# A change to a kernel

A Trainium2 kernel in Tile. Each change is traced through the code before it is run; then its result is given, and at the end why.

## The inputs

From the reference program:

~~~python
kernel_name = 'mk_gnn_ffn_d1_gnn_r8_df4d04'
~~~

The reference program's inputs, by name, type and shape:

~~~text
x: float32 [12500, 256]
src: int32 [200000]
dst: int32 [200000]
L0_gnn_W1: float32 [256, 256]
L0_gnn_b1: float32 [256]
L0_gnn_W2: float32 [256, 256]
L0_gnn_b2: float32 [256]
L0_gnn_W3: float32 [256, 256]
L0_gnn_b3: float32 [256]
L0_ffn_W_gat: float32 [256, 16]
L0_ffn_att_src: float32 [4, 4]
L0_ffn_att_dst: float32 [4, 4]
L0_ffn_b_gat: float32 [16]
L0_ffn_ln_gamma: float32 [16]
L0_ffn_ln_beta: float32 [16]
L0_ffn_W1: float32 [4, 256, 512]
L0_ffn_b1: float32 [4, 512]
L0_ffn_W2: float32 [4, 512, 256]
L0_ffn_b2: float32 [4, 256]
L0_ffn_edge_index: int32 [2, 131072]
~~~

## The kernel

This version passes the check below. Parts that the changes do not touch are left out, as marked.

~~~python
from contextlib import ExitStack
import concourse.bass as bass
import concourse.tile as tile
from concourse import mybir
from concourse._compat import with_exitstack
F32 = mybir.dt.float32
BF16 = mybir.dt.bfloat16
I32 = mybir.dt.int32
AF = mybir.ActivationFunctionType
OP = mybir.AluOpType
AX = mybir.AxisListType
DVE = mybir.EngineType.DVE
PE = mybir.EngineType.PE
DRAM = bass.MemoryType.DRAM
PSUM = bass.MemoryType.PSUM
P = 128
D = 256
LN_EPS = 1e-5
# ... lines 19 to 25 stand in the diff
ROW_GROUP = 7
IN_RANGE = "a node tile's number, which this kernel clamps to the last tile"
NODE_BITS = 14
NODE_MASK = (1 << NODE_BITS) - 1
KEY_BIT = 1 << 29
TG16 = 16
def n_chunks(n_edges, n_tiles):
    return (n_edges + n_tiles * (P - 1)) // P
def row_bcast(ap, n):
    return bass.AP(tensor=ap.tensor, offset=ap.offset, ap=[[0, P], [1, n]])
# ... lines 36 to 39 left out
def drain(steps):
    for _ in steps:
        pass
@with_exitstack
def gnn_ffn_kernel(
# ... lines 45 to 59 left out
    ln_gamma,
    ln_beta,
# ... lines 62 to 65 left out
    edge_index,
    out,
):
    nc = tc.nc
    N = x.shape[0]
    NT = (N + P - 1) // P
# ... lines 72 to 78 stand in the diff
        return (EA * (min(N, (t + 1) * P) - t * P) + N * P - 1) // (N * P) + 1
    caps = [share(t) for t in range(NT)]
    CAP = caps[0]
    def row_len(n):
        k = 1
        while k * P < n:
            k *= 2
        return k
    LA, LB = row_len(EA), row_len(EB)
    const = ctx.enter_context(tc.tile_pool(name="const", bufs=1))
    dram = ctx.enter_context(tc.tile_pool(name="dram", bufs=1, space=DRAM))
    diff = const.tile([P, P], F32, name="diff")
    nc.gpsimd.iota(diff, pattern=[[1, P]], base=0, channel_multiplier=-1,
                   allow_small_or_imprecise_dtypes=True)
# ... lines 93 to 98 stand in the diff
    pcol_i = const.tile([P, 1], I32, name="pcol_i")
    nc.gpsimd.iota(pcol_i, pattern=[[1, 1]], base=0, channel_multiplier=1)
    ident = const.tile([P, P], F32, name="ident")
    nc.vector.tensor_scalar(ident, diff, 0.0, None, op0=OP.is_equal)
    upto = const.tile([P, P], F32, name="upto")
    nc.vector.tensor_scalar(upto, diff, 0.0, None, op0=OP.is_ge)
    follow = const.tile([P, P], F32, name="follow")
    nc.vector.tensor_scalar(follow, diff, -1.0, None, op0=OP.is_equal)
    ones = const.tile([P, P], F32, name="ones")
    nc.vector.memset(ones, 1.0)
    bound = const.tile([P, 2], I32, name="bound")
    nc.gpsimd.iota(bound, pattern=[[1, 2]], base=0, channel_multiplier=1)
    nc.vector.tensor_scalar(bound, bound, 7 + NODE_BITS, KEY_BIT, op0=OP.logical_shift_left,
                            op1=OP.bitwise_or)
    bound_f = bound.bitcast(F32)
    signs = const.tile([P, 8], F32, name="signs")
    sign_i = const.tile([P, 8], I32, name="sign_i")
    for i in range(7):
        nc.vector.tensor_scalar(sign_i[:, i : i + 1], pcol_i, 1 << i, None, op0=OP.bitwise_and)
    nc.vector.memset(sign_i[:, 7:8], 0)
    nc.vector.tensor_copy(signs, sign_i)
    nc.vector.tensor_scalar(signs, signs, 0.0, 2.0, op0=OP.is_equal, op1=OP.mult)
# ... lines 121 to 131 stand in the diff
        return dram.tile([n_edges + P * tail], F32, name=tag + "keys"), tail
    def load_keys(pool, tag, s_ap, d_ap, n_edges, shifted=False):
        C, few = divmod(n_edges, P)
        def pair(name, a, n, eng):
            t = pool.tile([P, C], I32, name=tag + name)
            eng.dma_start(t, a[0 : P * C].rearrange("(p c) -> p c", c=C))
            if not few:
                return t, None
            u = pool.tile([P, 1], I32, name=tag + name + "1")
            nc.vector.memset(u, NODE_MASK)
            eng.dma_start(u[: n - P * C], a[P * C : n][:, None])
            return t, u
        d_i = pair("d_i", d_ap, n_edges, nc.sync)
        s_i = pair("s_i", s_ap, n_edges, nc.scalar)
        n_falls = None
        if shifted:
            assert few > 1
            n_i = pair("n_i", d_ap[1:n_edges], n_edges - 1, nc.scalar)
            n_falls = prep.tile([P, 2], F32, name="n_falls")
            for j in range(2):
                nc.vector.scalar_tensor_tensor(n_i[j], d_i[j], 0, n_i[j], op0=OP.add,
                                               op1=OP.is_gt, accum_out=n_falls[:, j : j + 1])
        for d, e in zip(d_i, s_i):
            if d is not None:
                nc.vector.tensor_scalar(d, d, NODE_BITS, KEY_BIT, op0=OP.logical_shift_left,
                                        op1=OP.bitwise_or)
                nc.vector.tensor_tensor(d, d, e, op=OP.bitwise_or)
        return d_i, n_falls
    def put_keys(keys, key, n_edges):
        C, few = divmod(n_edges, P)
# ... lines 162 to 168 stand in the diff
                av = a.rearrange("p (q s r) -> p q s r", s=2, r=j)
                bv = b.rearrange("p (q s r) -> p q s r", s=2, r=j)
                lo, hi = av[:, :, 0, :], av[:, :, 1, :]
                nc.vector.tensor_tensor(bv[:, :, 0, :], lo, hi, op=OP.min)
                nc.vector.tensor_tensor(bv[:, :, 1, :], lo, hi, op=OP.max)
                return
            q = k // (2 * j)
            av = a.rearrange("p (n d q s r) -> p n d q s r", d=2, q=q, s=2, r=j)
            bv = b.rearrange("p (n d q s r) -> p n d q s r", d=2, q=q, s=2, r=j)
            for d in range(2):
                lo, hi = av[:, :, d, :, 0, :], av[:, :, d, :, 1, :]
                nc.vector.tensor_tensor(bv[:, :, d, :, d, :], lo, hi, op=OP.min)
                nc.vector.tensor_tensor(bv[:, :, d, :, 1 - d, :], lo, hi, op=OP.max)
        def turned(a, b, sign):
            for c in range(0, blocks, 4):
                n = min(4, blocks - c)
                ps = psum.tile([P, 4 * P], F32, name="sort_ps")
                for i in range(n):
                    s = slice((c + i) * P, (c + i + 1) * P)
                    nc.tensor.transpose(ps[:, i * P : (i + 1) * P], a[:, s], ident)
                w = slice(c * P, (c + n) * P)
                if sign is None:
# ... lines 191 to 196 stand in the diff
            while j:
                stage(cur, nxt, k, j, False)
                cur, nxt = nxt, cur
                yield
                j //= 2
            k *= 2
        for level in range(8):
            sign = signs[:, level : level + 1]
            if level == 0:
                nc.vector.tensor_scalar(nxt, cur, sign, None, op0=OP.mult)
                cur, nxt = nxt, cur
            else:
# ... lines 209 to 212 left out
                while j:
                    stage(cur, nxt, 1 << level, j, level == 7)
                    cur, nxt = nxt, cur
# ... lines 216 to 218 left out
                cur, nxt = nxt, cur
# ... lines 220 to 227 left out
    def starts(pool, psum, tag, keys, length):
        rows = keys[0 : P * length].rearrange("(p c) -> p c", c=length)
        first = pool.tile([P, 1], F32, name=tag + "first")
        nc.scalar.dma_start(first, rows[:, 0:1])
        ps = psum.tile([P, P], F32, name="list_ps")
        nc.tensor.transpose(ps, first.to_broadcast([P, P]), ident)
        junk = pool.tile([P, P], F32, name=tag + "junk")
        r = pool.tile([P, 4], F32, name=tag + "r")
        nc.vector.tensor_scalar(junk, ps, bound_f[:, 0:1], None, op0=OP.is_lt, op1=OP.add,
                                accum_out=r[:, 0:1])
        nc.vector.tensor_scalar(r[:, 1:2], r[:, 0:1], -1.0, 0.0, op0=OP.add, op1=OP.max)
        r_i = pool.tile([P, 1], I32, name=tag + "r_i")
        nc.vector.tensor_copy(r_i, r[:, 1:2])
        row = pool.tile([P, length], F32, name=tag + "row")
        nc.gpsimd.indirect_dma_start(
            out=row, out_offset=None, in_=rows,
            in_offset=bass.IndirectOffsetOnAxis(ap=r_i[:, 0:1], axis=0))
        below = pool.tile([P, length], BF16, name=tag + "below")
        nc.vector.tensor_scalar(below, row, bound_f[:, 0:1], None, op0=OP.is_lt, op1=OP.add,
                                accum_out=r[:, 2:3])
        start = pool.tile([P, 1], F32, name=tag + "start")
        nc.vector.scalar_tensor_tensor(start, r[:, 1:2], float(length), r[:, 2:3], op0=OP.mult,
                                       op1=OP.add)
        return start
# ... lines 252 to 256 left out
    def chunk_list(pool, psum, tag, keys, n_edges, start, begin, n_list, emit):
        ps = psum.tile([P, P], F32, name="list_ps")
# ... lines 259 to 265 left out
        nc.vector.tensor_scalar(real, pcol, float(NT), None, op0=OP.is_lt)
# ... lines 267 to 271 left out
        two = pool.tile([P, 2], F32, name=tag + "two")
# ... lines 273 to 278 left out
        for c in range(0, n_list, P):
# ... lines 280 to 288 left out
            at = pool.tile([P, 4], F32, name=tag + "at")
# ... lines 290 to 295 left out
            edges = pool.tile([P, P], F32, name=tag + "edges", bufs=2)
# ... lines 297 to 301 left out
    def moments(pool, rows, n, mv, rstd):
        for i in range(n):
            six = pool.tile([P, 6], F32, name="six")
            nc.vector.bn_stats(six, rows[:, i, :])
            nc.vector.bn_aggr(mv[:, i, :], six)
        nc.vector.tensor_scalar(rstd, mv[:, :n, 1], LN_EPS, None, op0=OP.add)
        nc.scalar.activation(rstd, rstd, AF.Sqrt)
        nc.vector.reciprocal(rstd, rstd)
    def load_x(t, g0, g1):
        if g1 * P > N:
            nc.vector.memset(t[:, : g1 - g0], 0.0)
        whole = min(g1, N // P)
        if whole > g0:
            nc.sync.dma_start(t[:, : whole - g0],
                              x[g0 * P : whole * P].rearrange("(t p) d -> p t d", p=P))
# ... lines 317 to 325 stand in the diff
    n_ov = const.tile([1, 2], I32, name="n_ov")
    nodes_cm = tc.tile_pool(name="nodes", bufs=1)
    nodes = nodes_cm.__enter__()
    a_src = nodes.tile([P, CAP, NTP], I32, name="a_src_l")
# ... lines 330 to 336 stand in the diff
    xn = xn_cm.__enter__().tile([P, NT, D], F32, name="xn")
    pre = ExitStack()
    prep = pre.enter_context(tc.tile_pool(name="prep", bufs=1))
    lps = pre.enter_context(tc.tile_pool(name="lps", bufs=2, space=PSUM))
    with tc.tile_pool(name="keysA", bufs=1) as pool:
# ... lines 342 to 351 stand in the diff
        nc.tensor.matmul(ps[:1, :1], n_falls[:, j : j + 1], ones[:, 0:1], start=(j == 0),
                         stop=(j == 1))
    falls_i = prep.tile([1, 1], I32, name="falls_i")
    nc.vector.tensor_copy(falls_i, ps[:1, :1])
    unsorted = nc.values_load(falls_i[0:1, 0:1], min_val=0, max_val=EA,
                              skip_runtime_bounds_check_because="a count of edges")
    with tc.If(unsorted > 0):
        with tc.tile_pool(name="sortA", bufs=1) as pool, tc.tile_pool(
            name="sortA_ps", bufs=2, space=PSUM
        ) as sps:
            one = pool.tile([P, LA], F32, name="a_one")
            two = pool.tile([P, LA], F32, name="a_two")
            rows = keys_a[0 : P * LA].rearrange("(p c) -> p c", p=P)
# ... lines 365 to 377 left out
    lpool = lists.enter_context(tc.tile_pool(name="lists", bufs=1))
# ... lines 379 to 381 left out
    mine = lpool.tile([P, CAP * P + 1], F32, name="mine")
# ... lines 383 to 391 left out
    ps = lps.tile([P, P], F32, name="list_ps")
# ... lines 393 to 398 left out
    KG = 512 // NTP
    for k0 in range(0, CAP, KG):
        n = min(KG, CAP - k0)
        ps = lps.tile([P, KG, NTP], F32, name="turn_ps")
# ... lines 403 to 415 left out
    LO = 16
# ... lines 417 to 424 left out
    with tc.tile_pool(name="deg", bufs=1) as pool, tc.tile_pool(
        name="deg_ps", bufs=2, space=PSUM
    ) as dps:
# ... lines 428 to 435 left out
        step = 1
# ... lines 437 to 464 left out
        ps = lps.tile([P, P], F32, name="list_ps")
        nc.tensor.transpose(ps[:, :NTP], deg_t, ident[:NTP, :NTP])
        nc.vector.tensor_scalar(dis, ps[:, :NTP], 1.0, None, op0=OP.add)
    with tc.tile_pool(name="first", bufs=2) as work:
# ... lines 469 to 482 left out
        with tc.tile_pool(name="ov", bufs=1) as pool:
# ... lines 484 to 489 left out
            def keep(c, edges, at):
                e_i = edges.bitcast(I32)
                s_i = pool.tile([P, P], I32, name="ov_s")
                nc.vector.tensor_scalar(s_i, e_i, NODE_MASK, None, op0=OP.bitwise_and)
                nc.sync.dma_start(ov_src[c : c + P], s_i)
                t_i = pool.tile([P, P], I32, name="ov_t")
                nc.vector.tensor_scalar(t_i, e_i, NODE_BITS, NODE_MASK,
                                        op0=OP.logical_shift_right, op1=OP.bitwise_and)
                nc.vector.tensor_scalar(at[:, 2:3], at[:, 0:1], float(P), None, op0=OP.mult)
                lo = pool.tile([P, P], F32, name="ov_l")
                nc.vector.tensor_scalar(lo, t_i, at[:, 2:3], None, op0=OP.subtract)
                nc.sync.dma_start(ov_lo[c : c + P], lo)
                h_i = pool.tile([P, 1], I32, name="ov_h")
                nc.vector.tensor_copy(h_i, at[:, 0:1])
                nc.sync.dma_start(ov_hi[c : c + P][:, None], h_i)
# ... lines 505 to 515 left out
    rest = nc.values_load(n_ov[0:1, 0:1], min_val=0, max_val=NCA,
                          skip_runtime_bounds_check_because="a count of chunks")
    def beyond(tag, width, psum, base, values):
        with tc.For_i(0, rest, 1) as i, tc.tile_pool(name=tag, bufs=1) as pool:
            s_i = pool.tile([P, 1], I32, name="o_s")
            nc.sync.dma_start(s_i, ov_src[bass.ds(i, 1), :].rearrange("o p -> p o"))
            lo = pool.tile([P, 1], F32, name="o_l")
# ... lines 523 to 525 left out
            oh = pool.tile([P, P], F32, name="o_oh")
# ... lines 527 to 531 left out
            h = nc.values_load(h_i[0:1, 0:1], engines=[eng], min_val=0, max_val=NT - 1,
                               skip_runtime_bounds_check_because=IN_RANGE)
            if base is None:
                a = dis[:, bass.ds(h, 1)]
                nc.vector.tensor_tensor(a, a, pm, op=OP.add)
            else:
                a = pool.tile([P, D], F32, name="o_a")
                nc.sync.dma_start(a, base[bass.ds(h, 1)].rearrange("o p d -> (o p) d"))
                nc.vector.tensor_tensor(a, a, pm, op=OP.add)
                nc.sync.dma_start(base[bass.ds(h, 1)].rearrange("o p d -> (o p) d"), a)
    with tc.tile_pool(name="od_ps", bufs=1, space=PSUM) as ops:
        beyond("od", 1, ops, None, lambda pool, s_i: ones[:, 0:1])
# ... lines 544 to 579 stand in the diff
            eng.tensor_scalar(xn[:, t, :], xn[:, t, :], dis[:, t : t + 1], None, op0=OP.mult)
        nc.sync.dma_start(tables[0][g0 * P : g1 * P].rearrange("(t p) d -> p t d", p=P),
                          xn[:, g0:g1, :])
    for g0, g1 in groups:
        nc.scalar.dma_start(bases[0][g0:g1].rearrange("t p d -> p t d"), xn[:, g0:g1, :])
    xn_cm.__exit__(None, None, None)
    with tc.tile_pool(name="gwork", bufs=3) as work, tc.tile_pool(
        name="gmsg", bufs=24
    ) as msg, tc.tile_pool(name="second", bufs=1) as spool, tc.tile_pool(
        name="sps", bufs=1, space=PSUM
    ) as sps, tc.tile_pool(name="gps_m", bufs=2, space=PSUM) as ps_m, tc.tile_pool(
        name="gps_d", bufs=2, space=PSUM
    ) as ps_d:
        for t, w in zip(Ws, (gW1, gW2, gW3)):
# ... lines 594 to 600 stand in the diff
                nc.tensor.transpose(pt[:, k, :], rows[:, k * P : (k + 1) * P], ident)
            z = work.tile([P, 2, P], F32, name="z")
            nc.scalar.copy(z, pt)
            return z
        def times(z, w, width):
            po = ps_d.tile([P, D], F32, name="po")
            for k in range(2):
                nc.tensor.matmul(po[:, :width], z[:, k, :], w[:, k, :], start=(k == 0),
                                 stop=(k == 1))
            return po
        second = second_list(spool, sps)
        def finish(layer, t, pm):
            own = work.tile([P, D], F32, name="own")
# ... lines 614 to 628 left out
            if layer < 2:
# ... lines 630 to 634 left out
                row = work.tile([P, D], F32, name="row")
# ... lines 636 to 639 left out
            xt = work.tile([P, 1, D], F32, name="xt")
# ... lines 641 to 643 left out
            mv = work.tile([P, 1, 2], F32, name="mv1")
            moments(work, xt, 1, mv, stats[:, t : t + 1, 1])
            nc.vector.tensor_copy(stats[:, t : t + 1, 0], mv[:, :, 0])
            xn = work.tile([P, D], F32, name="xn")
            nc.vector.tensor_scalar(xn, xt[:, 0], stats[:, t, 0:1], stats[:, t, 1:2],
                                    op0=OP.subtract, op1=OP.mult)
# ... lines 650 to 657 stand in the diff
                nc.gpsimd.indirect_dma_start(
                    out=m, out_offset=None, in_=tables[layer],
                    in_offset=bass.IndirectOffsetOnAxis(ap=s_i[:, 0:1], axis=0))
                return m
            beyond(f"o{layer}", D, ps_m, bases[layer], rows_of)
            steps = iter(())
            for t in range(NT):
                pm = ps_m.tile([P, D], F32, name="pm")
                for k in range(caps[t]):
                    m = msg.tile([P, D], F32, name="m")
                    nc.gpsimd.indirect_dma_start(
                        out=m, out_offset=None, in_=tables[layer],
                        in_offset=bass.IndirectOffsetOnAxis(ap=a_src[:, k, t : t + 1], axis=0))
                    oh = msg.tile([P, P], F32, name="oh")
                    nc.vector.tensor_scalar(oh, cols, a_lo[:, k, t : t + 1], None,
                                            op0=OP.is_equal)
                    nc.tensor.matmul(pm, oh, m, start=(k == 0), stop=(k == caps[t] - 1))
                    if k % 3 == 2:
                        next(steps, None)
                drain(steps)
# ... lines 678 to 792 stand in the diff
            tmp16.rearrange("p t (h e) -> p t h e", e=EXPERTS),
            agg.rearrange("p t (h e) -> p t h e", e=EXPERTS),
            den[:, :, :, None].to_broadcast([P, NT, HEADS, EXPERTS]))
        nc.vector.tensor_add(tmp16, tmp16, bg)
        mu = gat.tile([P, NT], F32, name="mu")
        nc.vector.tensor_reduce(mu, tmp16, axis=AX.X, op=OP.add)
        nc.vector.tensor_scalar(mu, mu, 1.0 / HE, None, op0=OP.mult)
        nc.vector.tensor_sub(tmp16, tmp16, mu[:, :, None].to_broadcast([P, NT, HE]))
        sq = gat.tile([P, NT, HE], F32, name="sq")
        nc.vector.tensor_mul(sq, tmp16, tmp16)
        nc.vector.tensor_reduce(mu, sq, axis=AX.X, op=OP.add)
# ... lines 804 to 810 left out
        nc.vector.tensor_reduce(sc, tmp16.rearrange("p t (h e) -> p t e h", e=EXPERTS),
                                axis=AX.X, op=OP.add)
# ... lines 813 to 822 left out
        nc.vector.tensor_reduce(mu, sc, axis=AX.X, op=OP.max)
# ... lines 824 to 826 left out
        nc.vector.tensor_reduce(mu, sc, axis=AX.X, op=OP.add)
        nc.vector.reciprocal(mu, mu)
        nc.vector.tensor_mul(gates, sc, mu[:, :, None].to_broadcast([P, NT, EXPERTS]))
    with tc.tile_pool(name="fw", bufs=1) as fw, tc.tile_pool(
        name="fwork", bufs=2
    ) as work, tc.tile_pool(name="fps", bufs=2, space=PSUM) as fps:
# ... lines 833 to 839 left out
        pb = fps.tile([P, 2 * D], F32, name="pt")
# ... lines 841 to 845 left out
        TG = 4
# ... lines 847 to 865 left out
                    ps = fps.tile([P, TG * P], F32, name="ps")
# ... lines 867 to 910 left out
~~~

## The check

Each version is built for the chip and then run in the instruction-level simulator with its race detector on. The run must end, and the outputs must be finite and agree with the reference within bounds. A version can fail by a data race, a semaphore race, a deadlock, NaN or inf, wrong values, a read of memory that it has not written, or a refusal by the build. The simulator fills memory that was never written with NaN and refuses most reads of bytes that still belong to an earlier tile. Tile gives a tile its slot at its first write; tiles of one tag take their slots in the order in which the code first writes them, while other ready work may be reordered; a deadlock over slots is found when the kernel is built.

## Change 1, to the kernel above

~~~diff
--- before.py
+++ after.py
@@ -19,7 +19,8 @@
 HEADS = 4
 EXPERTS = 4
 HE = HEADS * EXPERTS
-GATHERED = HE + HEADS
+SUMS = HE + HEADS
+ROW = SUMS + HEADS
 FF = 512
 FC = FF // P
 FAR = -1.0e30
@@ -72,7 +73,11 @@
     EA = dst.shape[0]
     EB = edge_index.shape[1]
     NCA = n_chunks(EA, NT)
-    NCB = n_chunks(EB, NT)
+    M = NT * P
+    EL = EB + M
+    assert EB % P == 0 and EL % P == 0 and M <= 1 << NODE_BITS
+    COLS = EL // P
+    BLOCK = max(b for b in range(1, P + 1) if COLS % b == 0)
     NTP = (NT + TG16 - 1) // TG16 * TG16
     groups = [(t, min(t + ROW_GROUP, NT)) for t in range(0, NT, ROW_GROUP)]
     def share(t):
@@ -93,6 +98,8 @@
     cols = const.tile([P, P], F32, name="cols")
     nc.gpsimd.iota(cols, pattern=[[1, P]], base=0, channel_multiplier=0,
                    allow_small_or_imprecise_dtypes=True)
+    cols_h = const.tile([P, P], BF16, name="cols_h")
+    nc.vector.tensor_copy(cols_h, cols)
     pcol = const.tile([P, 1], F32, name="pcol")
     nc.gpsimd.iota(pcol, pattern=[[1, 1]], base=0, channel_multiplier=1,
                    allow_small_or_imprecise_dtypes=True)
@@ -121,11 +128,13 @@
     nc.vector.tensor_scalar(signs, signs, -1.0, None, op0=OP.add)
     dis = const.tile([P, NTP], F32, name="dis")
     stats = const.tile([P, NT, 2], F32, name="stats")
-    hb = const.tile([P, NT, GATHERED], F32, name="hb")
-    ad = const.tile([P, NT, 2 * HEADS], F32, name="ad")
-    b_src = const.tile([P, (NCB + P - 1) // P * P], I32, name="b_src")
-    b_lo = const.tile([P, (NCB + P - 1) // P * P], F32, name="b_lo")
-    hi_b = const.tile([1, (NCB + P - 1) // P * P], I32, name="hi_b")
+    b_src = const.tile([P, COLS], I32, name="b_src")
+    goes_on = const.tile([P, COLS], F32, name="goes_on")
+    fence = const.tile([P, COLS], F32, name="fence")
+    first_dst = const.tile([P, 1], I32, name="first_dst")
+    first_end = const.tile([P, 1], I32, name="first_end")
+    held = const.tile([P, 1], F32, name="held")
+    last_at = const.tile([P, NT], I32, name="last_at")
     def key_space(tag, n_edges, length):
         room = P * length + (CAP + 1) * P
         tail = (room - n_edges + P - 1) // P
@@ -162,7 +171,7 @@
         nc.scalar.dma_start(keys[0 : P * C].rearrange("(p c) -> p c", c=C), key[0].bitcast(F32))
         if few:
             nc.scalar.dma_start(keys[P * C : n_edges][:, None], key[1].bitcast(F32)[:few])
-    def sort_rows(pool, psum, tag, cur, nxt, length):
+    def sort_rows(pool, psum, tag, cur, nxt, length, merge=False):
         blocks = length // P
         def stage(a, b, k, j, up):
             if up:
@@ -191,6 +200,26 @@
                     nc.scalar.copy(b[:, w], ps[:, : n * P])
                 else:
                     nc.vector.tensor_scalar(b[:, w], ps[:, : n * P], sign, None, op0=OP.mult)
+        if merge:
+            turned(cur, nxt, None)
+            cur, nxt = nxt, cur
+            yield
+            j = P // 2
+            while j:
+                stage(cur, nxt, P, j, True)
+                cur, nxt = nxt, cur
+                yield
+                j //= 2
+            turned(cur, nxt, None)
+            cur, nxt = nxt, cur
+            yield
+            j = length // 2
+            while j:
+                stage(cur, nxt, length, j, True)
+                cur, nxt = nxt, cur
+                yield
+                j //= 2
+            return cur
         k = 2
         while k < length:
             j = k // 2
@@ -317,9 +346,11 @@
         if whole < g1:
             nc.sync.dma_start(t[: N - whole * P, whole - g0], x[whole * P : N])
     x2_d = dram.tile([NT * P, D], F32, name="x2_d")
-    ht_d = dram.tile([NT * P, GATHERED], F32, name="ht_d")
+    ht_d = dram.tile([M, ROW], F32, name="ht_d")
+    st_d = dram.tile([EL + P, ROW], F32, name="st_d")
     keys_a, tail_a = key_space("a_", EA, LA)
-    keys_b, tail_b = key_space("b_", EB, LB)
+    keys_b = dram.tile([P * LB], F32, name="b_keys")
+    keys_m = dram.tile([2 * P * LB], F32, name="m_keys")
     ov_src = dram.tile([(NCA + P - 1) // P * P, P], I32, name="ov_src")
     ov_lo = dram.tile([(NCA + P - 1) // P * P, P], F32, name="ov_lo")
     ov_hi = dram.tile([(NCA + P - 1) // P * P], I32, name="ov_hi")
@@ -330,7 +361,7 @@
     a_lo = nodes.tile([P, CAP, NTP], F32, name="a_lo")
     Ws = [nodes.tile([P, 2, D], F32, name=f"gw{i}") for i in range(3)]
     bs = [nodes.tile([P, D], F32, name=f"gb{i}") for i in range(3)]
-    wg = nodes.tile([P, 2, HE], F32, name="wg")
+    wg = nodes.tile([P, 2, ROW], F32, name="wg")
     tables = [dram.tile([NT * P, D], F32, name=f"table{i}") for i in range(3)]
     bases = [dram.tile([NT, P, D], F32, name=f"base{i}") for i in range(3)]
     xn_cm = tc.tile_pool(name="xn", bufs=1)
@@ -342,10 +373,9 @@
         key, n_falls = load_keys(pool, "a_", src, dst, EA, shifted=True)
         for g0, g1 in groups:
             load_x(xn[:, g0:g1], g0, g1)
-        none = pool.tile([P, max(tail_a, tail_b)], F32, name="none")
+        none = pool.tile([P, tail_a], F32, name="none")
         nc.vector.memset(none, NO_EDGE)
-        for keys, n, tail in ((keys_a, EA, tail_a), (keys_b, EB, tail_b)):
-            nc.scalar.dma_start(keys[n:].rearrange("(p c) -> p c", p=P), none[:, :tail])
+        nc.scalar.dma_start(keys_a[EA:].rearrange("(p c) -> p c", p=P), none)
         put_keys(keys_a, key, EA)
     ps = lps.tile([P, P], F32, name="list_ps")
     for j in range(2):
@@ -544,36 +574,109 @@
     nc.scalar.activation(dis, dis, AF.Sqrt)
     nc.vector.reciprocal(dis, dis)
     def second_list(pool, psum):
-        key, _ = load_keys(pool, "b_", edge_index[0], edge_index[1], EB)
-        put_keys(keys_b, key, EB)
-        yield
-        one = pool.tile([P, LB], F32, name="b_one")
-        two = pool.tile([P, LB], F32, name="b_two")
-        rows = keys_b[0 : P * LB].rearrange("(p c) -> p c", p=P)
-        nc.sync.dma_start(one, rows)
-        done = yield from sort_rows(pool, psum, "b_", one, two, LB)
-        nc.sync.dma_start(rows, done)
-        yield
-        start = starts(pool, psum, "b_", keys_b, LB)
-        yield
-        def keep(c, edges, at):
-            e_i = edges.bitcast(I32)
-            ps = psum.tile([P, 2, P], F32, name="sort_ps")
-            nc.tensor.transpose(ps[:, 0, :], edges, ident)
-            nc.tensor.transpose(ps[0:1, 1, :], at[:, 0:1], ident)
-            nc.vector.tensor_copy(hi_b[:, c : c + P], ps[0:1, 1, :])
-            nc.vector.tensor_scalar(b_src[:, c : c + P], ps.bitcast(I32)[:, 0, :], NODE_MASK,
-                                    None, op0=OP.bitwise_and)
-            t_i = pool.tile([P, P], I32, name="b_t")
-            nc.vector.tensor_scalar(t_i, e_i, NODE_BITS, NODE_MASK, op0=OP.logical_shift_right,
-                                    op1=OP.bitwise_and)
-            nc.vector.tensor_scalar(at[:, 2:3], at[:, 0:1], float(P), None, op0=OP.mult)
-            lo = pool.tile([P, P], F32, name="b_l")
-            nc.vector.tensor_scalar(lo, t_i, at[:, 2:3], None, op0=OP.subtract)
-            ps = psum.tile([P, P], F32, name="sort_ps")
-            nc.tensor.transpose(ps, lo, ident)
-            nc.vector.tensor_copy(b_lo[:, c : c + P], ps)
-        yield from chunk_list(pool, psum, "b_", keys_b, EB, start, start, NCB, keep)
+        d_i = pool.tile([P, LB], I32, name="b_d")
+        s_i = pool.tile([P, LB], I32, name="b_s")
+        C = EB // P
+        assert C == LB
+        nc.sync.dma_start(d_i, edge_index[1].rearrange("(p c) -> p c", c=C))
+        nc.scalar.dma_start(s_i, edge_index[0].rearrange("(p c) -> p c", c=C))
+        one = pool.tile([P, 2 * LB], F32, name="b_one")
+        two = pool.tile([P, 2 * LB], F32, name="b_two")
+        hi = pool.tile([P, LB], F32, name="b_hi")
+        lo = pool.tile([P, LB], F32, name="b_lo")
+        yield
+        cur = one[:, :LB]
+        nc.vector.tensor_scalar(cur.bitcast(I32), d_i, NODE_BITS + 1, KEY_BIT | 1 << NODE_BITS,
+                                op0=OP.logical_shift_left, op1=OP.bitwise_or)
+        nc.vector.tensor_tensor(cur.bitcast(I32), cur.bitcast(I32), s_i, op=OP.bitwise_or)
+        yield
+        nc.vector.tensor_scalar(s_i, d_i, 7, None, op0=OP.logical_shift_right)
+        nc.scalar.copy(hi, s_i)
+        nc.vector.tensor_scalar(s_i, d_i, P - 1, None, op0=OP.bitwise_and)
+        nc.scalar.copy(lo, s_i)
+        yield
+        done = yield from sort_rows(pool, psum, "b_", cur, two[:, :LB], LB)
+        nc.sync.dma_start(keys_b.rearrange("(p c) -> p c", c=LB), done)
+        yield
+        half = P // 2
+        nc.sync.dma_start(one[:half], keys_b.rearrange("(p c) -> p c", c=2 * LB))
+        node = pool.tile([P, 2 * LB], I32, name="node")
+        nc.gpsimd.iota(node, pattern=[[-1, 2 * LB]], base=2 * LB - 1, channel_multiplier=0)
+        up = pool.tile([P, 2], F32, name="up")
+        nc.vector.tensor_scalar(up[:, 0:1], pcol, -float(2 * LB), float((P - 1) * 2 * LB),
+                                op0=OP.mult, op1=OP.add)
+        yield
+        nc.vector.tensor_scalar(node, node, up[:, 0:1], float(NODE_MASK), op0=OP.add, op1=OP.min)
+        up_i = two.bitcast(I32)
+        nc.vector.tensor_scalar(up_i[half:], node[half:], NODE_BITS + 1, KEY_BIT,
+                                op0=OP.logical_shift_left, op1=OP.bitwise_or)
+        yield
+        nc.vector.tensor_tensor(one.bitcast(I32)[half:], up_i[half:], node[half:],
+                                op=OP.bitwise_or)
+        yield
+        done = yield from sort_rows(pool, psum, "b_", one, two, 2 * LB, merge=True)
+        nc.sync.dma_start(keys_m.rearrange("(p c) -> p c", c=2 * LB), done)
+        yield
+        all_i = pool.tile([P, COLS], I32, name="all_i")
+        nc.sync.dma_start(all_i, keys_m[0:EL].rearrange("(p c) -> p c", c=COLS).bitcast(I32))
+        yield
+        nc.vector.tensor_scalar(b_src, all_i, NODE_MASK, None, op0=OP.bitwise_and)
+        flag = node[:, :COLS]
+        nc.vector.tensor_scalar(flag, all_i, NODE_BITS, 1, op0=OP.logical_shift_right,
+                                op1=OP.bitwise_and)
+        nc.vector.tensor_copy(goes_on, flag)
+        nc.vector.tensor_scalar(first_dst, all_i[:, 0:1], NODE_BITS + 1, NODE_MASK,
+                                op0=OP.logical_shift_right, op1=OP.bitwise_and)
+        yield
+        nc.vector.tensor_scalar(fence, goes_on, 1.0, -FAR, op0=OP.subtract, op1=OP.mult)
+        nc.gpsimd.iota(node[:, :COLS], pattern=[[1, COLS]], base=-1, channel_multiplier=0)
+        at = two[:, :COLS]
+        nc.vector.tensor_copy(at, node[:, :COLS])
+        yield
+        end = pool.tile([P, 4], F32, name="end")
+        nc.vector.scalar_tensor_tensor(at, goes_on, float(2 * COLS), at, op0=OP.mult, op1=OP.add)
+        nc.vector.tensor_reduce(end[:, 0:1], at, axis=AX.X, op=OP.min)
+        nc.vector.tensor_scalar(held, end[:, 0:1], float(COLS), FAR, op0=OP.is_lt, op1=OP.mult)
+        nc.vector.tensor_scalar(end[:, 0:1], end[:, 0:1], float(COLS - 1), None, op0=OP.min)
+        nc.vector.tensor_scalar(end[:, 1:2], pcol, float(COLS), None, op0=OP.mult)
+        nc.vector.tensor_add(end[:, 1:2], end[:, 1:2], end[:, 0:1])
+        nc.vector.tensor_scalar(end[:, 2:3], pcol, float(EL), None, op0=OP.add)
+        nc.vector.tensor_sub(end[:, 2:3], end[:, 2:3], end[:, 1:2])
+        nc.vector.scalar_tensor_tensor(end[:, 3:4], end[:, 0:1], 0.0, end[:, 2:3], op0=OP.is_lt,
+                                       op1=OP.mult)
+        nc.vector.tensor_add(first_end, end[:, 1:2], end[:, 3:4])
+        yield
+        ps = psum.tile([P, P], F32, name="count_ps")
+        step = 8
+        for c in range(0, C, step):
+            hi_1 = pool.tile([P, step, P], BF16, name="hi_1", bufs=2)
+            lo_1 = pool.tile([P, step, P], BF16, name="lo_1", bufs=2)
+            for i in range(step):
+                nc.vector.tensor_scalar(hi_1[:, i], cols_h, hi[:, c + i : c + i + 1], None,
+                                        op0=OP.is_equal)
+                nc.vector.tensor_scalar(lo_1[:, i], cols_h, lo[:, c + i : c + i + 1], None,
+                                        op0=OP.is_equal)
+            for i in range(step):
+                nc.tensor.matmul(ps, hi_1[:, i], lo_1[:, i], start=(c + i == 0),
+                                 stop=(c + i == C - 1))
+            yield
+        upto_n = pool.tile([P, P], F32, name="upto_n")
+        nc.vector.tensor_copy(upto_n, ps)
+        sums = pool.tile([P, P + 1], F32, name="sums")
+        nc.vector.tensor_tensor_scan(out=sums[:, :P], data0=ones, data1=upto_n, initial=0.0,
+                                     op0=OP.mult, op1=OP.add)
+        yield
+        ps = psum.tile([P, 2, P], F32, name="sort_ps")
+        nc.tensor.matmul(ps[:, 0, 0:1], upto, sums[:, P - 1 : P], start=True, stop=True)
+        nc.vector.tensor_sub(sums[:, P : P + 1], ps[:, 0, 0:1], sums[:, P - 1 : P])
+        nc.vector.scalar_tensor_tensor(sums[:, P : P + 1], pcol, float(P), sums[:, P : P + 1],
+                                       op0=OP.mult, op1=OP.add)
+        nc.vector.scalar_tensor_tensor(sums[:, :P], sums[:, :P], sums[:, P : P + 1], cols,
+                                       op0=OP.add, op1=OP.add)
+        yield
+        ps = psum.tile([P, 2, P], F32, name="sort_ps")
+        nc.tensor.transpose(ps[:, 0, :], sums[:, :P], ident)
+        nc.vector.tensor_copy(last_at, ps[:, 0, :NT])
     for g0, g1 in groups:
         for t in range(g0, g1):
             eng = nc.vector if t % 2 else nc.gpsimd
@@ -594,7 +697,16 @@
             nc.sync.dma_start(t, w.rearrange("(k p) f -> p k f", p=P))
         for t, b in zip(bs, (gb1, gb2, gb3)):
             nc.sync.dma_start(t, row_bcast(b, D))
-        nc.sync.dma_start(wg, W_gat.rearrange("(k p) f -> p k f", p=P))
+        nc.sync.dma_start(wg[:, :, :HE], W_gat.rearrange("(k p) f -> p k f", p=P))
+        for i, a in enumerate((att_src, att_dst)):
+            v = work.tile([P, HE], F32, name="att")
+            nc.scalar.dma_start(v, row_bcast(a, HE))
+            wa = work.tile([P, 2, HE], F32, name="wa")
+            nc.vector.tensor_tensor(wa, wg[:, :, :HE], v[:, None, :].to_broadcast([P, 2, HE]),
+                                    op=OP.mult)
+            nc.vector.tensor_reduce(wg[:, :, HE + i * HEADS : HE + (i + 1) * HEADS],
+                                    wa.rearrange("p k (h e) -> p k h e", e=EXPERTS),
+                                    axis=AX.X, op=OP.add)
         def transposed(rows):
             pt = ps_d.tile([P, 2, P], F32, name="pt")
             for k in range(2):
@@ -650,8 +762,10 @@
             yield
             z = transposed(xn)
             yield
-            ph = times(z, wg, HE)
-            nc.vector.tensor_copy(hb[:, t, :HE], ph[:, :HE])
+            ph = times(z, wg, ROW)
+            hr = work.tile([P, ROW], F32, name="hr")
+            nc.vector.tensor_copy(hr, ph[:, :ROW])
+            nc.sync.dma_start(ht_d[t * P : (t + 1) * P], hr)
         for layer in range(3):
             def rows_of(pool, s_i):
                 m = pool.tile([P, D], F32, name="o_m")
@@ -678,115 +792,147 @@
                 steps = finish(layer, t, pm)
                 next(steps)
                 next(steps)
-                for _ in range(3):
+                for _ in range(2):
                     next(second, None)
             drain(steps)
-        drain(second)
+            if layer == 1:
+                drain(second)
     nodes_cm.__exit__(None, None, None)
     gates = const.tile([P, NT, EXPERTS], F32, name="gates")
-    G = 4
-    chunk_groups = [(k, min(k + G, NCB)) for k in range(0, NCB, G)]
-    with tc.tile_pool(name="gat", bufs=1) as gat, tc.tile_pool(name="gatw", bufs=3) as work:
+    with tc.tile_pool(name="gat", bufs=1) as gat:
+        state_rows = st_d[0:EL].rearrange("(p c) w -> p c w", c=COLS)
+        ends = gat.tile([P, 2 * SUMS], F32, name="ends")
+        def by_head(v, n):
+            return v[:, :, None, :].to_broadcast([P, HEADS, EXPERTS, n])
+        with tc.tile_pool(name="rows", bufs=3) as rows, tc.tile_pool(
+            name="gatw", bufs=2
+        ) as work:
+            before = gat.tile([P, ROW], F32, name="before")
+            nc.gpsimd.indirect_dma_start(
+                out=before, out_offset=None, in_=ht_d,
+                in_offset=bass.IndirectOffsetOnAxis(ap=first_dst[:, 0:1], axis=0))
+            last_fill, last_m, last_st = before[:, SUMS:], None, None
+            for c0 in range(0, COLS, BLOCK):
+                w = slice(c0, c0 + BLOCK)
+                g = rows.tile([P, BLOCK, ROW], F32, name="g")
+                for c in range(BLOCK):
+                    nc.gpsimd.indirect_dma_start(
+                        out=g[:, c, :], out_offset=None, in_=ht_d,
+                        in_offset=bass.IndirectOffsetOnAxis(ap=b_src[:, c0 + c : c0 + c + 1],
+                                                            axis=0))
+                own = work.tile([P, HEADS, BLOCK], F32, name="own")
+                for h in range(HEADS):
+                    nc.vector.scalar_tensor_tensor(own[:, h], goes_on[:, w], 1.0,
+                                                   g[:, :, SUMS + h], op0=OP.subtract,
+                                                   op1=OP.mult)
+                fill = work.tile([P, HEADS, BLOCK], F32, name="fill")
+                for h in range(HEADS):
+                    nc.vector.tensor_tensor_scan(out=fill[:, h], data0=goes_on[:, w],
+                                                 data1=own[:, h], initial=last_fill[:, h : h + 1],
+                                                 op0=OP.mult, op1=OP.subtract)
+                last_fill = fill[:, :, BLOCK - 1]
+                e = work.tile([P, HEADS, BLOCK], F32, name="e")
+                nc.vector.tensor_tensor(e, g[:, :, HE:SUMS].rearrange("p c h -> p h c"), fill,
+                                        op=OP.add)
+                nc.vector.scalar_tensor_tensor(e, e, 0.2, e, op0=OP.mult, op1=OP.max)
+                m = work.tile([P, HEADS, BLOCK + 1], F32, name="m")
+                if last_m is None:
+                    nc.vector.memset(m[:, :, 0:1], FAR)
+                else:
+                    nc.vector.tensor_copy(m[:, :, 0], last_m)
+                for h in range(HEADS):
+                    nc.vector.tensor_tensor_scan(out=m[:, h, 1:], data0=fence[:, w],
+                                                 data1=e[:, h], initial=m[:, h, 0:1],
+                                                 op0=OP.add, op1=OP.max)
+                last_m = m[:, :, BLOCK]
+                f = work.tile([P, 2, HEADS, BLOCK], F32, name="f")
+                nc.vector.tensor_tensor(f[:, 0], m[:, :, :BLOCK],
+                                        fence[:, None, w].to_broadcast([P, HEADS, BLOCK]),
+                                        op=OP.add)
+                nc.vector.tensor_sub(f[:, 0], f[:, 0], m[:, :, 1:])
+                nc.vector.tensor_sub(f[:, 1], e, m[:, :, 1:])
+                nc.scalar.activation(f, f, AF.Exp)
+                mg = work.tile([P, HEADS, EXPERTS, BLOCK], F32, name="mg")
+                nc.vector.tensor_mul(
+                    mg, g[:, :, :HE].rearrange("p c (h e) -> p h e c", e=EXPERTS),
+                    by_head(f[:, 1], BLOCK))
+                st = rows.tile([P, BLOCK, ROW], F32, name="st")
+                for j in range(SUMS):
+                    h = j // EXPERTS if j < HE else j - HE
+                    nc.vector.tensor_tensor_scan(
+                        out=st[:, :, j], data0=f[:, 0, h],
+                        data1=mg[:, h, j % EXPERTS] if j < HE else f[:, 1, h],
+                        initial=0.0 if last_st is None else last_st[:, j : j + 1],
+                        op0=OP.mult, op1=OP.add)
+                last_st = st[:, BLOCK - 1]
+                nc.scalar.copy(st[:, :, SUMS:].rearrange("p c h -> p h c"), m[:, :, 1:])
+                nc.sync.dma_start(state_rows[:, w, :], st)
+            nc.vector.tensor_copy(ends[:, :SUMS], last_st[:, :SUMS])
+            nc.vector.tensor_copy(
+                ends[:, SUMS : SUMS + HE].rearrange("p (h e) -> p h e", e=EXPERTS),
+                last_m[:, :, None].to_broadcast([P, HEADS, EXPERTS]))
+            nc.vector.tensor_copy(ends[:, SUMS + HE :], last_m)
+        with tc.tile_pool(name="carry_ps", bufs=1, space=PSUM) as cps:
+            pc = cps.tile([SUMS, 3, P], F32, name="pc")
+            nc.tensor.transpose(pc[:, 0, :], ends[:, :SUMS], ident)
+            nc.tensor.transpose(pc[:, 1, :], ends[:, SUMS:], ident)
+            nc.tensor.transpose(pc[:, 2, :], held.to_broadcast([P, SUMS]), ident)
+            row = gat.tile([SUMS, 3, P], F32, name="row")
+            nc.vector.tensor_copy(row, pc)
+            top = gat.tile([SUMS, P + 1], F32, name="top")
+            nc.vector.memset(top[:, 0:1], FAR)
+            nc.vector.tensor_tensor_scan(out=top[:, 1:], data0=row[:, 2], data1=row[:, 1],
+                                         initial=FAR, op0=OP.add, op1=OP.max)
+            fac = gat.tile([SUMS, 2, P], F32, name="fac")
+            nc.vector.tensor_add(fac[:, 0], top[:, :P], row[:, 2])
+            nc.vector.tensor_sub(fac[:, 0], fac[:, 0], top[:, 1:])
+            nc.vector.tensor_sub(fac[:, 1], row[:, 1], top[:, 1:])
+            nc.scalar.activation(fac, fac, AF.Exp)
+            nc.vector.tensor_mul(fac[:, 1], fac[:, 1], row[:, 0])
+            total = gat.tile([SUMS, P + 1], F32, name="total")
+            nc.vector.memset(total[:, 0:1], 0.0)
+            nc.vector.tensor_tensor_scan(out=total[:, 1:], data0=fac[:, 0], data1=fac[:, 1],
+                                         initial=0.0, op0=OP.mult, op1=OP.add)
+            mine = gat.tile([P, ROW], F32, name="mine")
+            nc.gpsimd.indirect_dma_start(
+                out=mine, out_offset=None, in_=st_d,
+                in_offset=bass.IndirectOffsetOnAxis(ap=first_end[:, 0:1], axis=0))
+            pb = cps.tile([P, 2, SUMS], F32, name="pb")
+            nc.tensor.transpose(pb[:, 0, :], total[:, :P], ident[:SUMS, :SUMS])
+            nc.tensor.transpose(pb[:, 1, :], top[:, :P], ident[:SUMS, :SUMS])
+            came = gat.tile([P, 2, SUMS], F32, name="came")
+            nc.vector.tensor_copy(came, pb)
+        mix = gat.tile([P, 2, HEADS], F32, name="mix")
+        both = gat.tile([P, HEADS], F32, name="both")
+        nc.vector.tensor_tensor(both, came[:, 1, HE:], mine[:, SUMS:], op=OP.max)
+        nc.vector.tensor_sub(mix[:, 0], came[:, 1, HE:], both)
+        nc.vector.tensor_sub(mix[:, 1], mine[:, SUMS:], both)
+        nc.scalar.activation(mix, mix, AF.Exp)
+        for i, v in enumerate((came[:, 0], mine)):
+            nc.vector.tensor_mul(
+                v[:, :HE].rearrange("p (h e) -> p h e", e=EXPERTS),
+                v[:, :HE].rearrange("p (h e) -> p h e", e=EXPERTS),
+                mix[:, i, :, None].to_broadcast([P, HEADS, EXPERTS]))
+            nc.vector.tensor_mul(v[:, HE:SUMS], v[:, HE:SUMS], mix[:, i])
+        nc.vector.tensor_add(mine[:, :SUMS], mine[:, :SUMS], came[:, 0])
+        nc.gpsimd.indirect_dma_start(
+            out=st_d, out_offset=bass.IndirectOffsetOnAxis(ap=first_end[:, 0:1], axis=0),
+            in_=mine, in_offset=None)
+        ag = gat.tile([P, NT, ROW], F32, name="ag")
+        for t in range(NT):
+            nc.gpsimd.indirect_dma_start(
+                out=ag[:, t, :], out_offset=None, in_=st_d,
+                in_offset=bass.IndirectOffsetOnAxis(ap=last_at[:, t : t + 1], axis=0))
         tmp16 = gat.tile([P, NT, HE], F32, name="tmp16")
         def vec16(name, v):
             t = gat.tile([P, HE], F32, name=name)
             nc.sync.dma_start(t, row_bcast(v, HE))
-            return t, t[:, None, :].to_broadcast([P, NT, HE])
-        _, a_s = vec16("a_s", att_src)
-        _, a_d = vec16("a_d", att_dst)
-        _, bg = vec16("bg", b_gat)
-        _, gam = vec16("gam", ln_gamma)
-        _, bet = vec16("bet", ln_beta)
-        h_all = hb[:, :, :HE]
-        for a, o in ((a_s, hb[:, :, HE:]), (a_d, ad[:, :, :HEADS])):
-            nc.vector.tensor_mul(tmp16, h_all, a)
-            nc.vector.tensor_reduce(o, tmp16.rearrange("p t (h e) -> p t h e", e=EXPERTS),
-                                    axis=AX.X, op=OP.add)
-        nc.sync.dma_start(ht_d.rearrange("(t p) w -> p t w", p=P), hb)
-        a_src, a_dst, emax = hb[:, :, HE:], ad[:, :, :HEADS], ad[:, :, HEADS:]
-        nc.vector.tensor_copy(emax, a_src)
-        gm = gat.tile([P, NCB, GATHERED], F32, name="gm")
-        with tc.tile_pool(name="aps", bufs=2, space=PSUM) as aps:
-            for k0, k1 in chunk_groups:
-                n = k1 - k0
-                pl = aps.tile([P, G, P], F32, name="pl")
-                for i in range(n):
-                    nc.gpsimd.indirect_dma_start(
-                        out=gm[:, k0 + i, :], out_offset=None, in_=ht_d,
-                        in_offset=bass.IndirectOffsetOnAxis(ap=b_src[:, k0 + i : k0 + i + 1], axis=0))
-                    nc.tensor.transpose(pl[:, i, :],
-                                        b_lo[:, k0 + i : k0 + i + 1].to_broadcast([P, P]), ident)
-                neg = work.tile([P, G, P], F32, name="neg")
-                nc.vector.tensor_scalar(neg[:, :n], pl[:, :n], pcol, FAR, op0=OP.not_equal,
-                                        op1=OP.mult)
-                for i in range(n):
-                    k = k0 + i
-                    pa = aps.tile([P, HEADS, P], F32, name="pa", bufs=3)
-                    for j in range(HEADS):
-                        nc.tensor.transpose(
-                            pa[:, j, :],
-                            gm[:, k, HE + j : HE + j + 1].to_broadcast([P, P]), ident)
-                    held = work.tile([P, HEADS, P], F32, name="held")
-                    nc.vector.tensor_tensor(held, pa,
-                                            neg[:, i, None, :].to_broadcast([P, HEADS, P]),
-                                            op=OP.add)
-                    top = work.tile([P, HEADS], F32, name="top")
-                    nc.vector.tensor_reduce(top, held, axis=AX.X, op=OP.max)
-                    h = nc.values_load(hi_b[0:1, k : k + 1], engines=[DVE], min_val=0,
-                                       max_val=NT - 1, skip_runtime_bounds_check_because=IN_RANGE)
-                    e = ad[:, bass.ds(h, 1), HEADS:]
-                    nc.vector.tensor_tensor(e, e, top[:, None, :], op=OP.max)
-        nc.vector.tensor_add(emax, emax, a_dst)
-        nc.vector.scalar_tensor_tensor(emax, emax, 0.2, emax, op0=OP.mult, op1=OP.max)
-        ag = gat.tile([P, NT, GATHERED], F32, name="ag")
-        own = gat.tile([P, NT, HEADS], F32, name="own")
-        nc.vector.tensor_add(own, a_src, a_dst)
-        nc.vector.scalar_tensor_tensor(own, own, 0.2, own, op0=OP.mult, op1=OP.max)
-        nc.vector.tensor_sub(own, own, emax)
-        nc.scalar.activation(ag[:, :, HE:], own, AF.Exp)
-        nc.vector.tensor_mul(
-            ag[:, :, :HE].rearrange("p t (h e) -> p t h e", e=EXPERTS),
-            h_all.rearrange("p t (h e) -> p t h e", e=EXPERTS),
-            ag[:, :, HE:, None].to_broadcast([P, NT, HEADS, EXPERTS]))
-        with tc.tile_pool(name="bps", bufs=2, space=PSUM) as bps:
-            for k0, k1 in chunk_groups:
-                n = k1 - k0
-                pl = bps.tile([P, G, P], F32, name="pl")
-                for i in range(n):
-                    nc.tensor.transpose(pl[:, i, :],
-                                        b_lo[:, k0 + i : k0 + i + 1].to_broadcast([P, P]), ident)
-                at = work.tile([P, G, P], F32, name="at")
-                nc.vector.tensor_scalar(at[:, :n], pl[:, :n], pcol, None, op0=OP.is_equal)
-                pe = bps.tile([P, G, 2 * HEADS], F32, name="pe")
-                for i in range(n):
-                    h = nc.values_load(hi_b[0:1, k0 + i : k0 + i + 1], engines=[PE], min_val=0,
-                                       max_val=NT - 1, skip_runtime_bounds_check_because=IN_RANGE)
-                    nc.tensor.matmul(pe[:, i, :], at[:, i, :], ad[:, bass.ds(h, 1), :],
-                                     start=True, stop=True)
-                e = work.tile([P, G, HEADS], F32, name="e")
-                e = e[:, :n]
-                nc.vector.tensor_add(e, gm[:, k0:k1, HE:], pe[:, :n, :HEADS])
-                nc.vector.scalar_tensor_tensor(e, e, 0.2, e, op0=OP.mult, op1=OP.max)
-                nc.vector.tensor_sub(e, e, pe[:, :n, HEADS:])
-                nc.vector.tensor_scalar(e, e, 0.0, None, op0=OP.min)
-                mg = work.tile([P, G, GATHERED], F32, name="mg")
-                nc.scalar.activation(mg[:, :n, HE:], e, AF.Exp)
-                nc.vector.tensor_mul(
-                    mg[:, :n, :HE].rearrange("p t (h e) -> p t h e", e=EXPERTS),
-                    gm[:, k0:k1, :HE].rearrange("p t (h e) -> p t h e", e=EXPERTS),
-                    mg[:, :n, HE:, None].to_broadcast([P, n, HEADS, EXPERTS]))
-                for i in range(n):
-                    k = k0 + i
-                    oh = work.tile([P, P], F32, name="oh")
-                    nc.vector.tensor_scalar(oh, cols, b_lo[:, k : k + 1], None, op0=OP.is_equal)
-                    pg = bps.tile([P, GATHERED], F32, name="pg")
-                    nc.tensor.matmul(pg, oh, mg[:, i, :], start=True, stop=True)
-                    h = nc.values_load(hi_b[0:1, k : k + 1], engines=[DVE], min_val=0,
-                                       max_val=NT - 1, skip_runtime_bounds_check_because=IN_RANGE)
-                    a = ag[:, bass.ds(h, 1), :]
-                    nc.vector.tensor_tensor(a, a, pg[:, None, :], op=OP.add)
-        den = own
-        nc.vector.tensor_scalar(den, ag[:, :, HE:], 1e-16, None, op0=OP.add)
+            return t[:, None, :].to_broadcast([P, NT, HE])
+        bg = vec16("bg", b_gat)
+        gam = vec16("gam", ln_gamma)
+        bet = vec16("bet", ln_beta)
+        den = gat.tile([P, NT, HEADS], F32, name="den")
+        nc.vector.tensor_scalar(den, ag[:, :, HE:SUMS], 1e-16, None, op0=OP.add)
         nc.vector.reciprocal(den, den)
         agg = ag[:, :, :HE]
         nc.vector.tensor_mul(
~~~

### Trace

1. The hunks, in order.
- Constants: `SUMS` = 20, `ROW` = 24; `M`, `EL = EB + M`, `COLS = EL // P`, `BLOCK`.
- `const`: `cols_h` (bf16); `b_src`, `goes_on`, `fence` as [P, COLS]; `first_dst`, `first_end`, `held`, `last_at`. `hb` and `ad` go.
- `sort_rows` gains a `merge` path on tag `sort_ps`.
- DRAM: `ht_d` [M, 24], `st_d` [EL + P, 24], `keys_b` [P·LB], `keys_m` [2·P·LB].
- `wg` widens to 24 columns; `none` pads `keys_a` only.
- `second_list` is rewritten; PSUM tag `count_ps` replaces `list_ps` in `sps`.
- `wg[:, :, 16:24]` is filled by reduces; `finish` writes `ht_d` per tile; `second` is drained after layer 1.
- The GAT block becomes scans, a carry (`pc`, `pb`), and gathers and a scatter on `st_d`.

2. PSUM banks. The `gwork` block had `sort_ps` and `list_ps` at bufs 1, `pm` ×2, `pt` ×2 and `po` ×2, which is 8. With `count_ps` in place of `list_ps` the count is again 8. `pc` is 3·128·4 = 1536 B and `pb` is 160 B, one bank each, after those pools close. `count_ps` holds one group in its own bank, `start=(c + i == 0)`. The SBUF total is not formed here.

3. Does removing the `keys_b` padding leave unwritten keys? `assert C == LB` makes `keys_b` exactly EB long, and the DMA from `done` writes all of it before `one[:half]` reads it. `one[half:]` is written by the `bitwise_or`; its inputs `up_i[half:]` and `node[half:]` both start at partition 64. All of `one` is written before the merge.

4. Keys. An edge key is `d << 15 | KEY_BIT | 1 << 14 | s`; with d < 2^14 the shift stays below bit 29. A self key is `node << 15 | KEY_BIT | node`, flag bit clear, so it sorts ahead of that node's edges. `node` at partition 127 runs from 2·LB−1 down to 0, at partition 64 it starts at 64·2·LB−1, clamped to 16383. The lower half ascends and the upper half descends, a bitonic sequence. The merge compares partitions at distance 64…1 in the turned layout, turns back, then columns at LB…1. Self keys of nodes ≥ M sort past position EL and are cut off by `keys_m[0:EL]`.

5. `last_at`. `ps[hi, lo]` counts edges per node 128·hi + lo. The scan gives the inclusive row sum, `upto` the inclusive sum over rows, and the subtraction makes it exclusive. The result is n + count(dst ≤ n), the position of node n's last entry. For n = M−1 this is M−1+EB = EL−1, inside the rows that `state_rows` covers.

6. `wg` and `ht_d`. Columns 0:16 come by DMA, 16:20 from `att_src`, 20:24 from `att_dst`; `g[:, :, HE:SUMS]` and `g[:, :, SUMS + h]` read them in that sense. `ht_d[t * P : (t + 1) * P]` is written for t = 0…NT−1, all M rows, and every index in `b_src` and `first_dst` is below M.

7. Block scans. At a self entry `own` = −a_dst and `fill` = 0·state + a_dst; at an edge the state carries. `m` = max(fence + state, e); the worst sum is −2e30, finite in fp32, and its `Exp` is 0. Block 0 uses `FAR` and 0.0 as seeds. Block k reads `last_fill` and `last_m` of block k−1 while writing the other of 2 slots, and `last_st` with 3 slots; block k+1 reuses the slot only after those reads, which are traced earlier, so no slot cycle forms. `st` gets columns 0:20 from the scans and 20:24 from the copy. The last block ends at c0 + BLOCK = COLS.

8. Carry. `top[:, 0:1]` and `total[:, 0:1]` are memset, the scans write `1:`. The transposes read `total[:, :P]` and `top[:, :P]` on 20 partitions with `ident[:SUMS, :SUMS]`, both from partition 0. `came` is fully written and finite.

9. `first_end`. `at` = c − 1 + 2·COLS·goes_on, and `end[:, 0:1]` is its minimum, clamped to COLS−1. A partition whose first self entry sits at column 5 gets 4, row p·COLS + 4. A partition with no self entry gets COLS−1. Both rows lie below EL. A partition whose column 0 is a self entry gets −1; then `is_lt 0.0` is 1, `end[:, 3:4]` = EL + p − (p·COLS − 1), and `first_end` = EL + p.

10. Does that third case occur? The smallest key of all is node 0's self key, `KEY_BIT` alone, and it lands at `all_i[0, 0]`. So `goes_on[0, 0]` = 0, `at[0, 0]` = −1, `end[0, 1]` = −1, `end[0, 2]` = EL + 1, and `first_end[0]` = EL, for any input.

11. Who writes `st_d[EL : EL + P]` before the gather into `mine`? The writers of `st_d` are `nc.sync.dma_start(state_rows[:, w, :], st)`, with `state_rows = st_d[0:EL]…`, and the scatter `out=st_d … in_=mine`, which comes after the gather and depends on it. `st_d` is a new name, and its every use stands in the diff. No fill of the tail rows exists. The gather `out=mine … in_=st_d` with `first_end[0]` = EL is in bounds, since `st_d` has EL + P rows, but it reads 96 bytes that nothing wrote, and the simulator holds NaN there.

12. Following it. `mine[0, :]` is NaN in all 24 columns. `nc.vector.tensor_sub(mix[:, 1], mine[:, SUMS:], both)` gives NaN on partition 0 whatever the `max` made of it, and `nc.scalar.activation(mix, mix, AF.Exp)`, the products and the add carry it on. The scatter puts it back in row EL. By step 5 `last_at` never exceeds EL−1, so `ag` does not pick it up: the NaN lives in `mine` and `mix`, on the way, and not in `out`.

13. Remaining places. The scatter indices are unique, as the Trainium skill (DMA: Bandwidth & Descriptors) requires within one indirect scatter: each lies in its partition's own range or at EL + p. Tile orders gather, scatter and the `ag` gathers through the tile `st_d`. `den` is now its own tile, written before the reciprocal. The rule set for `op1=OP.subtract` in a scan is something the Trainium skill does not say.

14. Weighing. No printed line forces a refusal by the build, a race or a slot cycle, and the arithmetic of sort, scans and carry holds. The one fault certain on every schedule and input is the gather of row EL of `st_d`. `st_d` has its own tag in the `dram` pool and no earlier owner, so the read yields the NaN fill and not another tile's bytes. The forecast is a stop on NaN at that gather or at the `mix` arithmetic; a report as an unwritten read is second, and a pass needs the NaN to go unremarked in the dummy row.

Verdict before the run: it produces NaN or inf (chance of passing: 17 in 100).

### Result

The version produced NaN or inf.

~~~text
NonfiniteError: st_d_105 has 264 nan elements, 8.59375% of the runs that the gather moves
~~~

## Trying a fix

Step 11 found it. The 264 NaN elements of `st_d_105` are 11 rows of `ROW` = 24, and 264 of 128·24 is 8.59375%: eleven partitions begin with a self entry. A repair can write finite values to `st_d[EL : EL + P]` before the gather.

~~~diff
--- before.py
+++ after.py
@@ -895,4 +895,6 @@
                                          initial=0.0, op0=OP.mult, op1=OP.add)
             mine = gat.tile([P, ROW], F32, name="mine")
+            nc.vector.memset(mine, 0.0)
+            nc.sync.dma_start(st_d[EL : EL + P], mine)
             nc.gpsimd.indirect_dma_start(
                 out=mine, out_offset=None, in_=st_d,
~~~

Every row the gather can reach is now written. Zero sums and a zero maximum keep both arguments of `Exp` at or below 0, and the results return only to dummy rows that `last_at` never names. Tile orders store and gather through `st_d` and `mine`; no tile or PSUM bank is added. The remaining risk is a value error that the NaN hid, for example in the scan with `op1=OP.subtract`; a pass is likelier. Chance of passing: 87 in 100.

The patched version passed the check.

The run confirms that the fill removes the NaN and that the rest passes; the patched version was not run on a chip. The patch only quiets the check: the dummy rows never reach `out`, so by the code the output is the same as before. It keeps the whole change, but the gather into `mine` now waits for a memset and a store placed directly before it. The same fill could stand ahead of the block loop.

## Why change 1 failed

The deciding rule is the checker's: unwritten memory holds NaN, and a gather that moves NaN is refused even where no output depends on the row. Before the change there was no `st_d`; the attention block gathered only from `ht_d`, which one store from `hb` filled whole.

By the code only the checker objects: stale values pass through per-partition arithmetic to row EL + p, which is not read again. On a chip this is not run.

The trace in hindsight. Steps 9 to 11 decided it, and they hold.

Step 11 counted row EL alone, 96 bytes; the message implies 1056 bytes, which is step 9's third case on more partitions than the one that step 10 proves. The result settles step 14's doubt: the stop came as NaN at a gather, not at the `mix` arithmetic of step 12. The patched version keeps `op1=OP.subtract` in the scan and the same pools, so build and simulator accept step 13's open operand and the unsummed SBUF total. Step 2's count of 8 banks rested partly on left-out lines in `chunk_list`, `beyond` and `finish`.

To carry over. When a change adds spare rows to a DRAM tile as a dummy target for indirect indices, work out whether an index can reach them in a gather, and find the line that writes those rows before it.
